# A change to a kernel

A Trainium2 kernel in Tile. Each change is traced through the code before it is run; then its result is given, and at the end why.

## The inputs

From the reference program:

~~~python
kernel_name = 'mk_gnn_resnorm_d1_gnn_128_8f17db'
def setup_inputs(seed: int = 0):
    np.random.seed(seed)
    _w = jnp.asarray
    def _rec_inputs():
        import jax
        import jax.numpy as jnp
        _gk = jax.random.key(seed)
        x = -0.0008691 + 1 * jax.random.normal(jax.random.fold_in(_gk, 1), (50000, 128), jnp.float32)
        _s = jax.random.randint(jax.random.fold_in(_gk, 2), (800000,), 0, 50000, jnp.int32)
        _d = jax.random.randint(jax.random.fold_in(_gk, 3), (800000,), 0, 50000, jnp.int32)
        _loop = jnp.arange(50000, dtype=jnp.int32)
        src = jnp.concatenate([_s, _d, _loop])
        dst = jnp.concatenate([_d, _s, _loop])
        _o = jnp.argsort(dst, stable=True)
        src = src[_o]
        dst = dst[_o]
        edge_type_2 = jax.random.randint(jax.random.fold_in(_gk, 12), (1650000,), 0, 2, jnp.int32)
        return x, src, dst, edge_type_2
    x, src, dst, edge_type_2 = _rec_inputs()
    def _L0_gnn_setup():
        import jax, jax.numpy as jnp
        import numpy as np
        IN_DIM = 128
        OUT_DIM = 128
        N_NODES = 10000
        N_EDGES = 640000
        key = jax.random.key(seed)
        ks = jax.random.split(key, 9)
        X = jax.random.normal(ks[0], (N_NODES, IN_DIM), dtype=jnp.float32)
        edge_index = jax.random.randint(ks[1], (2, N_EDGES), 0, N_NODES, dtype=jnp.int64)
        edge_types = jax.random.randint(ks[2], (N_EDGES,), 0, 2, dtype=jnp.int64)
        s = 1.0 / np.sqrt(IN_DIM)
        W_data = jax.random.uniform(ks[3], (OUT_DIM, IN_DIM), minval=-s, maxval=s, dtype=jnp.float32)
        b_data = jax.random.uniform(ks[4], (OUT_DIM,), minval=-s, maxval=s, dtype=jnp.float32)
        W_control = jax.random.uniform(ks[5], (OUT_DIM, IN_DIM), minval=-s, maxval=s, dtype=jnp.float32)
        b_control = jax.random.uniform(ks[6], (OUT_DIM,), minval=-s, maxval=s, dtype=jnp.float32)
        W_self = jax.random.uniform(ks[7], (OUT_DIM, IN_DIM), minval=-s, maxval=s, dtype=jnp.float32)
        b_self = jax.random.uniform(ks[8], (OUT_DIM,), minval=-s, maxval=s, dtype=jnp.float32)
        return {'X': X, 'edge_index': edge_index, 'edge_types': edge_types, 'W_data': W_data, 'b_data': b_data, 'W_control': W_control, 'b_control': b_control, 'W_self': W_self, 'b_self': b_self}
    _L0_gnn_all = _L0_gnn_setup()
    _L0_gnn_in = {k: v for k, v in _L0_gnn_all.items() if k in ('W_data', 'b_data', 'W_control', 'b_control', 'W_self', 'b_self', )}
    del _L0_gnn_all
    return {
        "x": x,
        "src": src,
        "dst": dst,
        "edge_type_2": edge_type_2,
        "L0_gnn_W_data": _L0_gnn_in["W_data"],
        "L0_gnn_b_data": _L0_gnn_in["b_data"],
        "L0_gnn_W_control": _L0_gnn_in["W_control"],
        "L0_gnn_b_control": _L0_gnn_in["b_control"],
        "L0_gnn_W_self": _L0_gnn_in["W_self"],
        "L0_gnn_b_self": _L0_gnn_in["b_self"],
    }
~~~

## The kernel

This version passes the check below. Parts that the changes do not touch are left out, as marked.

~~~python
import numpy as np
from contextlib import ExitStack
import concourse.bacc as bacc
import concourse.bass as bass
import concourse.tile as tile
from concourse import mybir
from concourse._compat import with_exitstack
from concourse.bass_utils import run_bass_kernel_spmd
from concourse.masks import make_identity
F32 = mybir.dt.float32
BF16 = mybir.dt.bfloat16
I32 = mybir.dt.int32
AF = mybir.ActivationFunctionType
ALU = mybir.AluOpType
AX = mybir.AxisListType
SP = mybir.EngineType.SP
DVE = mybir.EngineType.DVE
ACT = mybir.EngineType.Activation
N = 50000
D = 128
E = 1650000
P = 128
EPS = 1e-5
CH = 128
DST_PAD = 65536
R = 7
W = 36
Q = 4
B = 128
# ... lines 30 to 36 stand in the diff
LAST = REST - (RCH - 1) * CH
assert RCH <= C
GB = 10
# ... lines 40 to 45 stand in the diff
EPAD = NCH * CH
BIG = 16384.0
NB = 125
BLOCKS = N // NB
G = 8
BGROUPS = BLOCKS // G
QB = -(-BLOCKS // P)
assert NB * BLOCKS == N and G * BGROUPS == BLOCKS and (QB * P) % G == 0 and NCH < BIG
# ... lines 54 to 79 stand in the diff
    nc.sync.dma_start(first_i.rearrange("p b q -> p (b q)"), row_bcast(dst_first))
    base = keep.tile([P, BL, 1], F32, name="base")
    nc.vector.tensor_scalar(base, first_i[:, :, 0:1], 0.0, float(N - B), op0=ALU.max, op1=ALU.min)
    nc.vector.memset(base[:, 0:1, :], 0.0)
    nc.vector.memset(base[:, NBLK - 1:, :], float(N - B))
    begin = keep.tile([P, BL, Q], F32, name="begin")
    nc.vector.tensor_tensor(begin, first_i, base.to_broadcast([P, BL, Q]), op=ALU.subtract)
    nc.vector.tensor_scalar(begin, begin, 0.0, float(B - W), op0=ALU.max, op1=ALU.min)
    place_i = keep.tile([1, BL, Q], I32, name="place_i")
    nc.vector.tensor_copy(place_i, begin[0:1, :, :])
    nc.vector.tensor_tensor(begin, begin, base.to_broadcast([P, BL, Q]), op=ALU.add)
    base_i = keep.tile([1, BL], I32, name="base_i")
    nc.vector.tensor_copy(base_i, base[0:1, :, 0])
    shift = keep.tile([1, NBLK], F32, name="shift")
    nc.vector.memset(shift, 0.0)
    nc.vector.tensor_tensor(shift[:, 1:], base[0:1, 1:NBLK, 0], base[0:1, :NBLK - 1, 0], op=ALU.subtract)
    shift_i = keep.tile([1, NBLK], I32, name="shift_i")
    nc.vector.tensor_scalar(shift_i, shift, 0.0, float(B), op0=ALU.max, op1=ALU.min)
# ... lines 98 to 105 stand in the diff
        nc.vector.memset(to_row[:, t, t:t + 1], 1.0)
    bias = keep.tile([3, D], F32, name="bias")
    for i, b in enumerate((c["b_data"], c["b_ctrl"], c["b_self"])):
        nc.scalar.dma_start(bias[i:i + 1, :], row_bcast(b, 1))
    RING = 3
    sums = [keep.tile([P, 3, 2 * B], F32, name=f"sums{i}") for i in range(RING)]
    for t in sums:
# ... lines 113 to 140 stand in the diff
                              skip_runtime_bounds_check_because="it was clamped to this")
    def window(b):
        at = base_of(b)
        xw = stp.tile([B, D], F32, name="xw", bufs=5)
        nc.sync.dma_start(xw, x[bass.ds(at, B), :])
        xT = stp.tile([P, B], F32, name="xT", bufs=5)
        nc.sync.dma_start(xT, x_t[:, bass.ds(at, B)])
# ... lines 148 to 158 stand in the diff
        cnt = ohp.tile([P, Q, 2 * W], BF16, name="cnt")
        with nc.allow_low_precision(reason="whole numbers up to R + 1"):
            whole = [q for q in range(Q) if len(chunks_of(b, q)) == R]
            n = len(whole)
            nc.vector.tensor_reduce(cnt[:, :n, :], ohs[b][:, :n * R, :].rearrange("p (q r) w -> p q w r", r=R),
                                    AX.X, ALU.add)
            for q in steps_of(b):
                if q not in whole:
                    k = chunks_of(b, q)
                    nc.vector.tensor_reduce(cnt[:, q, :], ohs[b][:, k[0]:k[-1] + 1, :].rearrange("p r w -> p w r"),
                                            AX.X, ALU.add)
        cnts[b] = cnt
    SHARE = X // 2
    TURN = SHARE // Q
    RANGE = dict(min_val=0, max_val=N - 1, skip_runtime_bounds_check_because="a node's number")
    def single_rows(b, q):
        if q == 0:
            ys[b] = stp.tile([X, D], F32, name="yx", bufs=AHEAD + 2)
        g, i = divmod(b, GB)
        both = []
# ... lines 179 to 185 stand in the diff
                dma.dma_start(ys[b][row:row + 1, :], x[bass.ds(node, 1), :])
    def products(b, q):
        g, i = divmod(b, GB)
        acc = ps.tile([P, 3, W], F32, name="acc")
        ks = chunks_of(b, q)
        for k in ks:
            if k == C:
                r, y = X, ys.pop(b)
            else:
                r = LAST if b == NBLK - 1 and k == RCH - 1 else P
# ... lines 196 to 202 stand in the diff
            nc.tensor.matmul(acc[:, 2, :], to_row[:, t, :], cnts[b][:, q, t * W:(t + 1) * W],
                             start=t == 0, stop=t == 1)
        accs[b, q] = acc
    def add(b, q):
        at = nc.values_load(place_i[0:1, b, q:q + 1], engines=[DVE], min_val=0, max_val=B - W,
                            skip_runtime_bounds_check_because="it was clamped to this")
        part = sums[b % RING][:, :, bass.ds(at, W)]
        nc.vector.tensor_tensor(part, accs.pop((b, q)), part, op=ALU.add)
    def take_over(b):
        at = nc.values_load(shift_i[0:1, b:b + 1], engines=[ACT], min_val=0, max_val=B,
                            skip_runtime_bounds_check_because="it was clamped to this")
        nc.scalar.copy(sums[b % RING][:, :, :B], sums[(b - 1) % RING][:, :, bass.ds(at, B)])
    def layer(b):
        a = sums[b % RING]
        po = ps_o.tile([B, D], F32, name="po")
        nc.tensor.matmul(po, xTs.pop(b), c["wselfT"], start=True, stop=False)
        nc.tensor.matmul(po, a[0:3, 2, :B], bias, start=False, stop=False)
        for t in range(2):
            nc.tensor.matmul(po, a[:, t, :B], c["wmsgT"][:, t * D:(t + 1) * D], start=False, stop=t == 1)
        pos[b] = po
    def moments(b):
        h = stp.tile([B, D], F32, name="h")
        nc.vector.scalar_tensor_tensor(h, pos.pop(b), 0.0, xws.pop(b), op0=ALU.max, op1=ALU.add)
        st = stp.tile([B, 6], F32, name="st")
        nc.vector.bn_stats(st, h)
        mv = stp.tile([B, 2], F32, name="mv")
        nc.vector.bn_aggr(mv, st)
        sd = stp.tile([B, 1], F32, name="sd")
        nc.scalar.activation(sd, mv[:, 1:2], AF.Sqrt, bias=c["eps"][:B, :])
        hs[b], mvs[b], sds[b] = h, mv, sd
    def store(b):
        mv = mvs.pop(b)
        rstd = stp.tile([B, 1], F32, name="rstd")
        nc.vector.reciprocal(rstd, sds.pop(b))
        o = stp.tile([B, D], F32, name="o")
# ... lines 238 to 243 stand in the diff
        for b in range(3):
            window(b)
# ... lines 246 to 267 stand in the diff
                    moments(b - 1)
                if q == 0 and b + AHEAD < NBLK:
# ... lines 270 to 285 stand in the diff
    nc.vector.tensor_reduce(gap[:, 0:1], shift, AX.X, ALU.min)
    nc.vector.tensor_reduce(gap[:, 1:2], shift, AX.X, ALU.max)
# ... lines 288 to 298 stand in the diff
    nc.vector.tensor_copy(c["bad"], total)
def general(ctx, tc, c, x, src, dst, etype, out):
    nc = tc.nc
    ident, eps, wmsgT, wselfT = c["ident"], c["eps"], c["wmsgT"], c["wselfT"]
    const = ctx.enter_context(tc.tile_pool(name="gen", bufs=1))
    dram = ctx.enter_context(tc.tile_pool(name="dram", bufs=1, space=bass.MemoryType.DRAM))
    table = dram.tile([N, 2 * D], F32, name="table")
    cext = dram.tile([2, NCH], F32, name="cext")
    bounds = dram.tile([2, QB * P], I32, name="bounds")
    node = const.tile([P, NB], F32, name="node")
    nc.gpsimd.iota(node, pattern=[[1, NB]], base=0, channel_multiplier=0,
                   allow_small_or_imprecise_dtypes=True)
    base = const.tile([P, BLOCKS], F32, name="base")
    nc.gpsimd.iota(base, pattern=[[NB, BLOCKS]], base=0, channel_multiplier=0,
                   allow_small_or_imprecise_dtypes=True)
    bmsg = const.tile([P, 2, D], F32, name="bmsg")
    bself = const.tile([P, D], F32, name="bself")
    nc.sync.dma_start(bmsg[:, 0, :], row_bcast(c["b_data"]))
    nc.sync.dma_start(bmsg[:, 1, :], row_bcast(c["b_ctrl"]))
    nc.sync.dma_start(bself, row_bcast(c["b_self"]))
    first_t = const.tile([1, QB * P], I32, name="first_t")
    last_t = const.tile([1, QB * P], I32, name="last_t")
    most_t = const.tile([1, QB * P // G], I32, name="most_t")
    with tc.tile_pool(name="tab", bufs=2) as tab, \
            tc.tile_pool(name="rng", bufs=2) as rng, \
            tc.tile_pool(name="rng1", bufs=1) as rng1, \
            tc.tile_pool(name="tab_ps", bufs=2, space=bass.MemoryType.PSUM) as tab_ps:
        cmm = rng1.tile([P, 2, CPP], F32, name="cmm")
        dst_c = dst.rearrange("(p c e) -> p c e", p=P, e=CH)
        PART = 26
        for c0 in range(0, CPP, PART):
            c1 = min(c0 + PART, CPP)
            d_sb = rng.tile([P, PART, CH], I32, name="d_sb")
            nc.scalar.dma_start(d_sb[:, :c1 - c0, :], dst_c[:, c0:c1, :])
            nc.vector.tensor_reduce(cmm[:, 0, c0:c1], d_sb[:, :c1 - c0, :], AX.X, ALU.min)
            nc.vector.tensor_reduce(cmm[:, 1, c0:c1], d_sb[:, :c1 - c0, :], AX.X, ALU.max)
        nc.scalar.dma_start(cext.rearrange("m (p c) -> p m c", p=P), cmm)
        lo = rng1.tile([P, QB], F32, name="lo")
        hi = rng1.tile([P, QB], F32, name="hi")
        nc.gpsimd.iota(lo, pattern=[[P * NB, QB]], base=0, channel_multiplier=NB,
                       allow_small_or_imprecise_dtypes=True)
        nc.vector.tensor_scalar(hi, lo, float(NB), None, op0=ALU.add)
        PIECES = 8
        W = NCH // PIECES
        part_f = rng1.tile([P, QB, PIECES], F32, name="part_f")
        part_l = rng1.tile([P, QB, PIECES], F32, name="part_l")
        for i in range(PIECES):
            ext = rng.tile([P, 2, W], F32, name="ext")
            for m in range(2):
                nc.scalar.dma_start(ext[:, m, :], row_bcast(cext[m, i * W:(i + 1) * W]))
            num_f = rng.tile([P, W], F32, name="num_f")
            nc.gpsimd.iota(num_f, pattern=[[1, W]], base=i * W - int(BIG), channel_multiplier=0,
                           allow_small_or_imprecise_dtypes=True)
            num_l = rng.tile([P, W], F32, name="num_l")
            nc.gpsimd.iota(num_l, pattern=[[1, W]], base=i * W + 1, channel_multiplier=0,
                           allow_small_or_imprecise_dtypes=True)
            for q in range(QB):
                s_f = rng.tile([P, W], F32, name="s_f")
                nc.vector.scalar_tensor_tensor(s_f, ext[:, 1, :], lo[:, q:q + 1], num_f,
                                               op0=ALU.is_ge, op1=ALU.mult)
                nc.vector.tensor_reduce(part_f[:, q, i:i + 1], s_f, AX.X, ALU.min)
                s_l = rng.tile([P, W], F32, name="s_l")
                nc.vector.scalar_tensor_tensor(s_l, ext[:, 0, :], hi[:, q:q + 1], num_l,
                                               op0=ALU.is_lt, op1=ALU.mult)
                nc.vector.tensor_reduce(part_l[:, q, i:i + 1], s_l, AX.X, ALU.max)
        fl = rng1.tile([P, 2, QB], F32, name="fl")
        nc.vector.tensor_reduce(fl[:, 0, :], part_f, AX.X, ALU.min)
        nc.vector.tensor_reduce(fl[:, 1, :], part_l, AX.X, ALU.max)
        fl_i = rng1.tile([P, 2, QB], I32, name="fl_i")
        nc.vector.tensor_scalar(fl_i[:, 0, :], fl[:, 0, :], BIG, None, op0=ALU.add)
        nc.vector.tensor_copy(fl_i[:, 1, :], fl[:, 1, :])
        with nc.allow_non_contiguous_dma(reason="a few numbers"):
            for m in range(2):
                nc.scalar.dma_start(bounds[m].rearrange("(q p) -> p q", p=P), fl_i[:, m, :])
        nc.scalar.dma_start(first_t, bounds[0:1, :])
        nc.scalar.dma_start(last_t, bounds[1:2, :])
        span = rng1.tile([1, QB * P], F32, name="span")
        nc.vector.tensor_tensor(span, last_t, first_t, op=ALU.subtract)
        nc.vector.tensor_reduce(most_t, span.rearrange("o (g j) -> o g j", j=G), AX.X, ALU.max)
        J = 10
        rows = P * J
        def messages(x_sb, y_sb, np_, js):
            for j0 in range(0, js, 2):
# ... lines 382 to 386 left out
                nc.scalar.copy(xT[:, :n, :np_], pt[:, :n, :np_])
                py = tab_ps.tile([P, 2, 2 * D], F32, name="py")
                for j in range(n):
                    nc.tensor.matmul(py[:np_, j, :], xT[:, j, :np_], wmsgT, start=True, stop=True)
                    nc.vector.tensor_tensor(y_sb[:np_, j0 + j, :], py[:np_, j, :],
                                            bmsg[:np_].rearrange("p t d -> p (t d)"), op=ALU.add)
        for r0 in range(0, N, rows):
            n = min(rows, N - r0)
            np_, js = (P, J) if n == rows else (n, 1)
# ... lines 396 to 404 left out
    grp = ctx.enter_context(tc.tile_pool(name="grp", bufs=2))
    idxp = ctx.enter_context(tc.tile_pool(name="idxp", bufs=G))
    ohp = ctx.enter_context(tc.tile_pool(name="ohp", bufs=2))
    gat = ctx.enter_context(tc.tile_pool(name="gat", bufs=2 * U))
    ps = ctx.enter_context(tc.tile_pool(name="ps", bufs=2, space=bass.MemoryType.PSUM))
    ps_t = ctx.enter_context(tc.tile_pool(name="ps_t", bufs=2, space=bass.MemoryType.PSUM))
    CHUNK_OK = "the search for it gives no other number"
    def unit(first, lo_col, acc_ps, started):
        def load(ap, name):
            t = idxp.tile([P, U], I32, name=name)
            nc.sync.dma_start(t, ap[bass.ds(first * CH, U * CH)].rearrange("(p k) -> p k", k=U))
            return t
        s, t, d = load(src, "s"), load(etype, "t"), load(dst, "d")
        ctl = idxp.tile([P, U], F32, name="ctl")
        nc.vector.tensor_scalar(ctl, t, 0.0, None, op0=ALU.not_equal)
        idx = idxp.tile([P, U], I32, name="idx")
        nc.vector.scalar_tensor_tensor(idx, s, 2.0, ctl, op0=ALU.mult, op1=ALU.add)
        rel = idxp.tile([P, U], F32, name="rel")
        nc.vector.tensor_scalar(rel, d, lo_col, None, op0=ALU.subtract)
        oh = ohp.tile([P, U, NB], F32, name="oh")
        nc.vector.tensor_tensor(oh, rel[:, :, None].to_broadcast([P, U, NB]),
                                node[:, None, :].to_broadcast([P, U, NB]), op=ALU.is_equal)
        for k in range(U):
            y = gat.tile([P, D], F32, name="y")
            nc.gpsimd.indirect_dma_start(
                out=y, out_offset=None, in_=table_rows,
                in_offset=bass.IndirectOffsetOnAxis(ap=idx[:, k:k + 1], axis=0))
            nc.tensor.matmul(acc_ps, oh[:, k, :], y, start=not started and k == 0, stop=k == U - 1)
    with tc.For_i(0, BGROUPS, 1) as g:
        x_g = grp.tile([NB, G, D], F32, name="x_g")
        nc.scalar.dma_start(x_g, x[bass.ds(g * (G * NB), G * NB), :].rearrange("(j p) d -> p j d", p=NB))
        lo_g = grp.tile([P, G], F32, name="lo_g")
        nc.vector.tensor_copy(lo_g, base[:, bass.ds(g * G, G)])
        acc = grp.tile([NB, G, D], F32, name="acc")
        for j in range(G):
            first = nc.values_load(first_t[0:1, bass.ds(g * G + j, 1)], engines=[SP], min_val=0,
                                   max_val=NCH - U, skip_runtime_bounds_check_because=CHUNK_OK)
            px = ps_t.tile([P, NB], F32, name="px")
            nc.tensor.transpose(px, x_g[:, j, :], ident[:NB, :NB])
            xT_b = grp.tile([P, NB], F32, name="xT_b")
            nc.scalar.copy(xT_b, px)
            pa = ps.tile([NB, D], F32, name="pa")
            nc.tensor.matmul(pa, xT_b, wselfT, start=True, stop=False)
            unit(first, lo_g[:, j:j + 1], pa, True)
            nc.vector.tensor_tensor(acc[:, j, :], pa, bself[:NB, :], op=ALU.add)
        most = nc.values_load(most_t[0:1, bass.ds(g, 1)], min_val=-NCH, max_val=NCH,
                              skip_runtime_bounds_check_because=CHUNK_OK)
        with tc.If(most > U):
            with tc.For_i(0, G, 1) as j:
                lo_j = grp.tile([P, 1], F32, name="lo_j")
                nc.vector.tensor_copy(lo_j, lo_g[:, bass.ds(j, 1)])
                b = g * G + j
                f = nc.values_load(first_t[0:1, bass.ds(b, 1)], min_val=0, max_val=NCH - U,
                                   skip_runtime_bounds_check_because=CHUNK_OK)
                e = nc.values_load(last_t[0:1, bass.ds(b, 1)], min_val=0, max_val=NCH - U,
                                   skip_runtime_bounds_check_because=CHUNK_OK)
                with tc.For_i(f + U, e, U) as c:
                    pr = ps.tile([NB, D], F32, name="pr")
                    c = nc.s_assert_within(c, 0, NCH - U, skip_runtime_bounds_check_because=CHUNK_OK)
                    unit(c, lo_j, pr, False)
                    nc.vector.tensor_tensor(acc[:, bass.ds(j, 1), :], acc[:, bass.ds(j, 1), :],
                                            pr[:, None, :], op=ALU.add)
        h = grp.tile([NB, G, D], F32, name="h")
        nc.vector.scalar_tensor_tensor(h, acc, 0.0, x_g, op0=ALU.max, op1=ALU.add)
        mv = grp.tile([NB, G, 2], F32, name="mv")
        for j in range(G):
            st = grp.tile([NB, 6], F32, name="st")
            nc.vector.bn_stats(st, h[:, j, :])
            nc.vector.bn_aggr(mv[:, j, :], st)
        sd = grp.tile([NB, G], F32, name="sd")
        nc.scalar.activation(sd, mv[:, :, 1], AF.Sqrt, bias=eps[:NB, :])
        rstd = grp.tile([NB, G], F32, name="rstd")
        nc.vector.reciprocal(rstd, sd)
        o = grp.tile([NB, G, D], F32, name="o")
        for j in range(G):
            nc.vector.tensor_scalar(o[:, j, :], h[:, j, :], mv[:, j, 0:1], rstd[:, j:j + 1],
                                    op0=ALU.subtract, op1=ALU.mult)
        nc.sync.dma_start(out[bass.ds(g * (G * NB), G * NB), :].rearrange("(j p) d -> p j d", p=NB), o)
@with_exitstack
def gnn_resnorm(
    ctx: ExitStack,
    tc: tile.TileContext,
    x: bass.AP,
    x_t: bass.AP,
# ... lines 489 to 494 stand in the diff
    dst: bass.AP,
    etype: bass.AP,
    w_data: bass.AP,
    b_data: bass.AP,
    w_ctrl: bass.AP,
    b_ctrl: bass.AP,
    w_self: bass.AP,
    b_self: bass.AP,
    out: bass.AP,
):
    nc = tc.nc
    const = ctx.enter_context(tc.tile_pool(name="const", bufs=1))
    ident = const.tile([P, P], F32, name="ident")
    make_identity(nc, ident)
    eps = const.tile([P, 1], F32, name="eps")
    nc.vector.memset(eps, EPS)
    wmsgT = const.tile([P, 2 * D], F32, name="wmsgT")
    wselfT = const.tile([P, D], F32, name="wselfT")
    with tc.tile_pool(name="wts", bufs=2) as wts, \
            tc.tile_pool(name="wts_ps", bufs=2, space=bass.MemoryType.PSUM) as wts_ps:
        for w, o in ((w_data, wmsgT[:, :D]), (w_ctrl, wmsgT[:, D:]), (w_self, wselfT)):
            w_sb = wts.tile([P, D], F32, name="w_sb")
            nc.scalar.dma_start(w_sb, w)
            pw = wts_ps.tile([P, D], F32, name="pw")
            nc.tensor.transpose(pw, w_sb, ident)
            nc.scalar.copy(o, pw)
    bad = const.tile([1, 1], I32, name="bad")
# ... lines 522 to 530 stand in the diff
_FLOATS = ["x", "L0_gnn_W_data", "L0_gnn_b_data", "L0_gnn_W_control", "L0_gnn_b_control",
           "L0_gnn_W_self", "L0_gnn_b_self"]
def kernel(**inputs):
    arrays = {k: np.ascontiguousarray(inputs[k], dtype=np.float32) for k in _FLOATS}
    for k, pad in (("src", 0), ("dst", DST_PAD), ("edge_type_2", 0)):
# ... lines 536 to 555 stand in the diff
    r = run_bass_kernel_spmd(nc, [{f"in_{k}": a for k, a in arrays.items()}], core_ids=[0])
    return r.results[0]["out_0"]
~~~

## The check

Each version is built for the chip and then run in the instruction-level simulator with its race detector on. The run must end, and the outputs must be finite and agree with the reference within bounds. A version can fail by a data race, a semaphore race, a deadlock, NaN or inf, wrong values, a read of memory that it has not written, or a refusal by the build. The simulator fills memory that was never written with NaN and refuses most reads of bytes that still belong to an earlier tile. Tile gives a tile its slot at its first write; tiles of one tag take their slots in the order in which the code first writes them, while other ready work may be reordered; a deadlock over slots is found when the kernel is built. The race detector takes semaphore waits and drains, with what follows from them, as order. Queue order serves between TensorE's matmuls and transposes, except in the row-tile case below; on another engine it does not order a compute instruction's write after an earlier compute instruction's read, whatever the distance. It also counts as data races, when nothing orders them, two engines on one PSUM bank and 32-partition quadrant, reads included; two matmuls from different row tiles of one tiling mode into one bank and quadrant; and two Pool instructions in which different Q7 cores both read or both write the same 16 partitions, the cores being counted from each operand's start partition. A wait on an engine's compute instruction covers its earlier compute instructions. Most reads of SBUF or PSUM bytes last written under another tensor's name are refused, padding included.

## Change 1, to the kernel above

~~~diff
--- before.py
+++ after.py
@@ -30,7 +30,8 @@
 C = R * Q
 X = 96
 C1 = C + 1
-BE = C * CH + X
+F = 22
+BE = C * CH + Q * F + X
 NBLK = -(-E // BE)
 REST = E - (NBLK - 1) * BE
 RCH = -(-REST // CH)
@@ -40,6 +41,8 @@
 GROUPS = -(-NBLK // GB)
 GC = GB * C1
 AHEAD = 2
+RAHEAD = 5
+LOOP = 1024.0
 U = 35
 CPP = -(-(-(-E // CH) + U) // P)
 NCH = CPP * P
@@ -54,26 +57,38 @@
 TBL = GROUPS * GB
 def row_bcast(ap, n=P):
     return bass.AP(tensor=ap.tensor, offset=ap.offset, ap=[[0, n], *ap.ap])
-def straight(ctx, tc, c, x, x_t, src_t, dst_t, etype_t, src_x, dst_first, out):
+def straight(ctx, tc, c, x, x_t, src_t, dst_t, etype_t, src_f, dst_f, etype_f, src_x, dst_first, out):
     nc = tc.nc
     keep = ctx.enter_context(tc.tile_pool(name="keep", bufs=1))
     keep_ps = ctx.enter_context(tc.tile_pool(name="keep_ps", bufs=1, space=bass.MemoryType.PSUM))
     eds = ctx.enter_context(tc.tile_pool(name="eds", bufs=2))
     ohp = ctx.enter_context(tc.tile_pool(name="ohp", bufs=AHEAD + 1))
     gat = ctx.enter_context(tc.tile_pool(name="gat", bufs=70))
+    fil = ctx.enter_context(tc.tile_pool(name="fil", bufs=2))
     stp = ctx.enter_context(tc.tile_pool(name="stp", bufs=3))
     ps = ctx.enter_context(tc.tile_pool(name="ps", bufs=4, space=bass.MemoryType.PSUM))
-    ps_o = ctx.enter_context(tc.tile_pool(name="ps_o", bufs=2, space=bass.MemoryType.PSUM))
-    idx_g, d_g, t_g, one_g, col_g = {}, {}, {}, {}, {}
-    stats = keep.tile([P, 2, GROUPS], F32, name="stats")
+    ps_r = ctx.enter_context(tc.tile_pool(name="ps_r", bufs=1, space=bass.MemoryType.PSUM))
+    ps_l = ctx.enter_context(tc.tile_pool(name="ps_l", bufs=1, space=bass.MemoryType.PSUM))
+    ps_o = ctx.enter_context(tc.tile_pool(name="ps_o", bufs=1, space=bass.MemoryType.PSUM))
+    loads = {}
+    col_g, rk_g, v_g, cb_g, one_g = {}, {}, {}, {}, {}
+    stats = keep.tile([P, 2, 2, GROUPS], F32, name="stats")
+    loops = keep.tile([P, GROUPS], F32, name="loops")
+    one_s = {}
     def load_edges(g):
         t = eds.tile([1, GB * X], I32, name="one_g")
         nc.sync.dma_start(t, src_x[None, g * GB * X:(g + 1) * GB * X])
-        one_g[g] = t
-        for name, a, of in (("idx_g", src_t, idx_g), ("d_g", dst_t, d_g), ("t_g", etype_t, t_g)):
-            t = eds.tile([P, GC], I32, name=name)
-            nc.sync.dma_start(t, a[:, g * GC:(g + 1) * GC])
-            of[g] = t
+        one_s[g] = t
+        loads[g] = {}
+        for name, a in (("s", src_t), ("d", dst_t), ("t", etype_t)):
+            t = eds.tile([P, GB, C1], I32, name=name, bufs=1)
+            nc.sync.dma_start(t.rearrange("p b c -> p (b c)"), a[:, g * GC:(g + 1) * GC])
+            loads[g][name] = t
+        for name, a in (("sf", src_f), ("df", dst_f), ("tf", etype_f)):
+            t = eds.tile([P, GB, Q, F], I32, name=name, bufs=1)
+            nc.sync.dma_start(t.rearrange("p b q f -> p (b q f)"),
+                              row_bcast(a[g * GB * Q * F:(g + 1) * GB * Q * F]))
+            loads[g][name] = t
     load_edges(0)
     BL = TBL
     first_i = keep.tile([P, BL, Q], I32, name="first_i")
@@ -98,8 +113,23 @@
     num = keep.tile([P, 2 * W], F32, name="num")
     nc.gpsimd.iota(num, pattern=[[1, 2 * W]], base=0, channel_multiplier=0,
                    allow_small_or_imprecise_dtypes=True)
-    num_ps = keep_ps.tile([P, 2 * W], F32, name="num_ps")
+    FILL = Q * F + C
+    small = keep_ps.tile([P, 2 * W + F + 2 * FILL + 2], F32, name="small")
+    num_ps, rank_no_ps = small[:, :2 * W], small[:, 2 * W:2 * W + F]
+    lists = [small[:, 2 * W + F + i * FILL:][:, :FILL] for i in range(2)]
+    sums_at = [small[:Q * F, 2 * W + F + 2 * FILL + i:][:, :1] for i in range(2)]
     nc.vector.tensor_copy(num_ps, num)
+    ones_b = keep.tile([P, P], BF16, name="ones_b")
+    nc.vector.memset(ones_b, 1.0)
+    below = keep.tile([P, P], BF16, name="below")
+    nc.gpsimd.affine_select(out=below, in_=ones_b, pattern=[[1, P]], compare_op=ALU.is_gt, fill=0.0,
+                            base=0, channel_multiplier=-1)
+    rank_no = keep.tile([P, F], F32, name="rank_no")
+    nc.vector.tensor_scalar(rank_no, num[:, :F], -LOOP, None, op0=ALU.add)
+    nc.vector.tensor_copy(rank_no_ps, rank_no)
+    node_no = keep.tile([Q * F, 2 * P], F32, name="node_no")
+    nc.gpsimd.iota(node_no, pattern=[[1, 2 * P]], base=0, channel_multiplier=0,
+                   allow_small_or_imprecise_dtypes=True)
     to_row = keep.tile([P, 2, P], BF16, name="to_row")
     nc.vector.memset(to_row, 0.0)
     for t in range(2):
@@ -113,28 +143,133 @@
         nc.vector.memset(t, 0.0)
         nc.vector.memset(t[0:3, 2, :], 1.0)
         nc.vector.memset(t[0:2, 2, :], 0.0)
-    def columns(g):
-        d, t = d_g.pop(g), t_g.pop(g)
-        rel = eds.tile([P, GC], F32, name="rel")
-        first = begin[:, g * GB:(g + 1) * GB, :]
-        rel_b, d_b = (a.rearrange("p (b c) -> p b c", c=C1) for a in (rel, d))
-        nc.vector.tensor_tensor(rel_b[:, :, :C].rearrange("p b (q r) -> p b q r", r=R),
-                                d_b[:, :, :C].rearrange("p b (q r) -> p b q r", r=R),
-                                first[:, :, :, None].to_broadcast([P, GB, Q, R]), op=ALU.subtract)
-        nc.vector.tensor_tensor(rel_b[:, :, C:], d_b[:, :, C:], first[:, :, Q - 1:], op=ALU.subtract)
-        col = eds.tile([P, GC], F32, name="col_g")
+    def columns_of(d, t, first, name):
+        rel = eds.tile(list(d.shape), F32, name="rel" + name, bufs=1)
+        for r, a, f in first(rel, d):
+            nc.vector.tensor_tensor(r, a, f, op=ALU.subtract)
+        col = eds.tile(list(d.shape), F32, name="col" + name, bufs=1 if name else 2)
         nc.vector.tensor_scalar(col, t, 0.0, float(W), op0=ALU.not_equal, op1=ALU.mult)
         nc.vector.tensor_tensor(col, col, rel, op=ALU.add)
-        chk = eds.tile([P, GC], F32, name="chk")
+        return col, rel
+    def check(d, rel, at, name):
+        chk = eds.tile(list(d.shape), F32, name="chk" + name, bufs=1)
         nc.vector.scalar_tensor_tensor(chk, d, float(DST_PAD), rel, op0=ALU.is_lt, op1=ALU.mult)
-        nc.vector.tensor_reduce(stats[:, 0, g:g + 1], chk, AX.X, ALU.min)
-        nc.vector.tensor_reduce(stats[:, 1, g:g + 1], chk, AX.X, ALU.max)
-        col_g[g] = col
+        axes = AX.XY if len(d.shape) == 3 else AX.XYZ
+        nc.vector.tensor_reduce(at[0], chk, axes, ALU.min)
+        nc.vector.tensor_reduce(at[1], chk, axes, ALU.max)
+    def packed(src, col, name):
+        lim = eds.tile(list(col.shape), F32, name="lim" + name, bufs=1)
+        nc.vector.tensor_scalar(lim, col, 0.0, float(P - 1), op0=ALU.max, op1=ALU.min)
+        v = eds.tile(list(col.shape), F32, name="v" + name)
+        nc.vector.scalar_tensor_tensor(v, src, float(P), lim, op0=ALU.mult, op1=ALU.add)
+        return v
+    def columns(g):
+        a = loads.pop(g)
+        first = begin[:, g * GB:(g + 1) * GB, :]
+        steps = "p b (q r) -> p b q r"
+        def first_of(rel, d):
+            yield (rel[:, :, :C].rearrange(steps, r=R), d[:, :, :C].rearrange(steps, r=R),
+                   first[:, :, :, None].to_broadcast([P, GB, Q, R]))
+            yield rel[:, :, C:], d[:, :, C:], first[:, :, Q - 1:]
+        def first_of_f(rel, d):
+            yield rel, d, first[:, :, :, None].to_broadcast([P, GB, Q, F])
+        h = eds.tile([P, GB, Q, R + 1], BF16, name="h_loop", bufs=1)
+        nc.vector.memset(h, 0.0)
+        nc.vector.tensor_tensor(h[:, :, :, :R], a["s"][:, :, :C].rearrange(steps, r=R),
+                                a["d"][:, :, :C].rearrange(steps, r=R), op=ALU.is_equal)
+        rank = ps_r.tile([P, GB * Q, R + 1], F32, name="rank")
+        hs_ = h.rearrange("p b q r -> p (b q) r")
+        nc.tensor.matmul(rank, below, hs_, start=True, stop=False)
+        for r in range(R):
+            nc.tensor.matmul(rank[:, :, r + 1:], ones_b, hs_[:, :, r:r + 1].to_broadcast([P, GB * Q, R - r]),
+                             start=False, stop=r == R - 1)
+        col, rel = columns_of(a["d"], a["t"], first_of, "")
+        check(a["d"], rel, [stats[:, 0, m, g:g + 1] for m in range(2)], "")
+        col_f, rel_f = columns_of(a["df"], a["tf"], first_of_f, "_f")
+        check(a["df"], rel_f, [stats[:, 1, m, g:g + 1] for m in range(2)], "_f")
+        v = packed(a["s"], col, "")
+        v_f = packed(a["sf"], col_f, "_f")
+        cb = eds.tile([P, GB, C], F32, name="cb")
+        nc.vector.tensor_scalar(cb, a["t"][:, :, :C], 0.0, float(P), op0=ALU.not_equal, op1=ALU.mult)
+        nc.vector.tensor_tensor(cb, cb, a["d"][:, :, :C], op=ALU.add)
+        nc.vector.tensor_tensor(cb, cb, base[:, g * GB:(g + 1) * GB, :].to_broadcast([P, GB, C]), op=ALU.subtract)
+        rk = eds.tile([P, GB, C], F32, name="rk")
+        nc.vector.scalar_tensor_tensor(rk.rearrange(steps, r=R), h[:, :, :, :R], -LOOP,
+                                       rank.rearrange("p (b q) r -> p b q r", q=Q)[:, :, :, :R],
+                                       op0=ALU.mult, op1=ALU.add)
+        n = (min((g + 1) * GB, NBLK - 1) - g * GB) * Q
+        nc.vector.tensor_reduce(loops[:, g:g + 1], rank[:, :n, R:], AX.XY, ALU.min)
+        stay = eds.tile([P, GB, C], F32, name="stay")
+        nc.vector.scalar_tensor_tensor(stay, rk, F - LOOP, v[:, :, :C], op0=ALU.is_ge, op1=ALU.mult)
+        col_g[g], rk_g[g], v_g[g], cb_g[g], one_g[g] = col, rk, (stay, v_f), cb, a
+    def fill(b):
+        g, i = divmod(b, GB)
+        if i == 0:
+            columns(g)
+        if b == NBLK - 1:
+            idxs[b] = one_g[g]["s"][:, i, :]
+            return
+        stay, v_f = v_g[g]
+        two = lists[b % 2]
+        vf, cb = two[:, :Q * F], two[:, Q * F:]
+        nc.vector.tensor_copy(vf, v_f[:, i].rearrange("p q f -> p (q f)"))
+        nc.vector.tensor_copy(cb, cb_g[g][:, i, :])
+        m = fil.tile([P, C, F], F32, name="m")
+        nc.vector.tensor_tensor(m, rk_g[g][:, i, :, None].to_broadcast([P, C, F]),
+                                rank_no_ps[:, None, :].to_broadcast([P, C, F]), op=ALU.is_equal)
+        new = fil.tile([P, C, F], F32, name="new")
+        nc.vector.tensor_tensor(new.rearrange("p (q r) f -> p q r f", r=R), m.rearrange("p (q r) f -> p q r f", r=R),
+                                vf.rearrange("p (q f) -> p q f", f=F)[:, :, None, :].to_broadcast([P, Q, R, F]),
+                                op=ALU.mult)
+        v = fil.tile([P, C], F32, name="v_new")
+        nc.vector.tensor_reduce(v, new, AX.X, ALU.add)
+        vi = fil.tile([P, C], I32, name="vi")
+        nc.vector.tensor_tensor(vi, v, stay[:, i, :], op=ALU.add)
+        idx = fil.tile([P, C], I32, name="idx", bufs=RAHEAD + 2)
+        nc.vector.tensor_single_scalar(idx, vi, 7, op=ALU.logical_shift_right)
+        nc.vector.scalar_tensor_tensor(col_g[g][:, i, :C], idx, -float(P), vi, op0=ALU.mult, op1=ALU.add)
+        idxs[b] = idx
+        old = fil.tile([P, C, F], F32, name="old")
+        nc.vector.tensor_tensor(old, m, cb[:, :, None].to_broadcast([P, C, F]), op=ALU.mult)
+        by = fil.tile([P, Q, F], BF16, name="by")
+        with nc.allow_low_precision(reason="whole numbers below 256, one of them not 0"):
+            nc.vector.tensor_reduce(by, old.rearrange("p (q r) f -> p q f r", r=R), AX.X, ALU.add)
+        bys[b] = by
+    def left_out_columns(b):
+        if b < NBLK - 1:
+            pc = sums_at[b % 2]
+            nc.tensor.matmul(pc, bys.pop(b).rearrange("p q f -> p (q f)"), ones_b[:, 0:1], start=True, stop=True)
+            pcs[b] = pc
+    def left_out_matrix(b):
+        if b < NBLK - 1:
+            z = fil.tile([Q * F, 2, P], BF16, name="z")
+            at = fil.tile([Q * F, 1], F32, name="at")
+            nc.vector.tensor_copy(at, pcs.pop(b))
+            nc.vector.tensor_scalar(z.rearrange("p t n -> p (t n)"), node_no, at, None, op0=ALU.is_equal)
+            zs[b] = z
+    def left_out_numbers(b):
+        if b < NBLK - 1:
+            z = zs.pop(b)
+            pl = ps_l.tile([P, 3, P], F32, name="pl")
+            nc.tensor.matmul(pl[:, :2, :].rearrange("p t n -> p (t n)"), ones_b[:Q * F, :],
+                             z.rearrange("p t n -> p (t n)"), start=True, stop=True)
+            for t in range(2):
+                nc.tensor.matmul(pl[:, 2, :], to_row[:Q * F, t, :], z[:, t, :], start=t == 0, stop=t == 1)
+            pls[b] = pl
+    def left_out_rows(b):
+        if b < NBLK - 1:
+            rows = pls[b][:, :2, :B]
+            nc.vector.tensor_tensor(rows, rows, xTs[b][:, None, :].to_broadcast([P, 2, B]), op=ALU.mult)
+    def add_left_out(b):
+        if b < NBLK - 1:
+            part = sums[b % RING][:, :, :B]
+            nc.vector.tensor_tensor(part, pls.pop(b)[:, :, :B], part, op=ALU.add)
     def chunks_of(b, q):
         n = C1 if b < NBLK - 1 else RCH if b < NBLK else 0
         return range(q * R, max(q * R, min((q + 1) * R if q < Q - 1 else C1, n)))
     def steps_of(b):
         return [q for q in range(Q) if len(chunks_of(b, q))]
+    idxs, bys, pcs, zs, pls = {}, {}, {}, {}, {}
     ohs, cnts, ys, accs, xws, xTs, pos, hs, mvs, sds = {}, {}, {}, {}, {}, {}, {}, {}, {}, {}
     def base_of(b):
         return nc.values_load(base_i[0:1, b:b + 1], engines=[SP], min_val=0, max_val=N - B,
@@ -148,11 +283,9 @@
         xws[b], xTs[b] = xw, xT
     def onehot(b):
         g, i = divmod(b, GB)
-        if i == 0:
-            columns(g)
         n = C1 if b < NBLK - 1 else RCH
         oh = ohp.tile([P, C1, 2 * W], F32, name="oh")
-        nc.vector.tensor_tensor(oh[:, :n, :], col_g[g][:, i * C1:i * C1 + n, None].to_broadcast([P, n, 2 * W]),
+        nc.vector.tensor_tensor(oh[:, :n, :], col_g[g][:, i, :n, None].to_broadcast([P, n, 2 * W]),
                                 num_ps[:, None, :].to_broadcast([P, n, 2 * W]), op=ALU.is_equal)
         ohs[b] = oh
     def counts(b):
@@ -179,7 +312,7 @@
         for j, (eng, dma) in enumerate(((SP, nc.sync), (ACT, nc.scalar))):
             at = j * SHARE + q * TURN
             _, nodes = nc.values_load_multi_w_load_instructions(
-                one_g[g][0:1, i * X + at:i * X + at + TURN], engines=[eng], **RANGE)
+                one_s[g][0:1, i * X + at:i * X + at + TURN], engines=[eng], **RANGE)
             both.append([(dma, at + k, node) for k, node in enumerate(nodes)])
         for pair in zip(*both):
             for dma, row, node in pair:
@@ -196,7 +329,7 @@
                 y = gat.tile([P, D], F32, name="y")
                 nc.gpsimd.indirect_dma_start(
                     out=y[:r], out_offset=None, in_=x,
-                    in_offset=bass.IndirectOffsetOnAxis(ap=idx_g[g][:r, i * C1 + k:i * C1 + k + 1], axis=0))
+                    in_offset=bass.IndirectOffsetOnAxis(ap=idxs[b][:r, k:k + 1], axis=0))
             nc.tensor.matmul(acc[:, :2, :].rearrange("p t w -> p (t w)"), y[:r], ohs[b][:r, k, :],
                              start=k == ks[0], stop=k == ks[-1])
         for t in range(2):
@@ -238,6 +371,8 @@
         nc.vector.tensor_scalar(o, hs.pop(b), mv[:, 0:1], rstd, op0=ALU.subtract, op1=ALU.mult)
         nc.sync.dma_start(out[bass.ds(base_of(b), B), :], o)
     with tc.manual_schedule():
+        for b in range(RAHEAD):
+            fill(b)
         for b in range(AHEAD):
             onehot(b)
             counts(b)
@@ -246,22 +381,35 @@
         for b in range(AHEAD):
             for q in range(Q):
                 single_rows(b, q)
+        left_out_columns(0)
+        left_out_matrix(0)
+        left_out_numbers(0)
+        left_out_rows(0)
+        for b in range(1, RAHEAD):
+            left_out_columns(b)
+            left_out_matrix(b)
         for b in range(NBLK + 1):
             if b + 3 < NBLK:
                 window(b + 3)
             g, i = divmod(b, GB)
-            if i == GB // 2 and g + 1 < GROUPS:
+            if i == 1 and g + 1 < GROUPS:
                 load_edges(g + 1)
             if b > 0:
                 add(b - 1, steps_of(b - 1)[-1])
                 if b < NBLK:
                     take_over(b)
+            if b < NBLK:
+                add_left_out(b)
             qs = steps_of(b)
             for q in range(Q):
                 if q in qs:
                     products(b, q)
                 if q == 0 and b > 0:
                     layer(b - 1)
+                if q == 1:
+                    left_out_numbers(b + 1)
+                if q == 3:
+                    left_out_columns(b + RAHEAD)
                 if q in qs[:-1]:
                     add(b, q)
                 if q == 0 and b > 0:
@@ -270,16 +418,25 @@
                     onehot(b + AHEAD)
                 if q == 1 and b > 0:
                     store(b - 1)
+                if q == 1 and b + AHEAD < NBLK:
+                    counts(b + AHEAD)
+                if q == 2:
+                    left_out_rows(b + 1)
+                    if b + RAHEAD < NBLK:
+                        fill(b + RAHEAD)
+                if q == 3:
+                    left_out_matrix(b + RAHEAD)
                 if b + AHEAD < NBLK - 1:
                     single_rows(b + AHEAD, q)
-                if q == 1 and b + AHEAD < NBLK:
-                    counts(b + AHEAD)
     ones = keep.tile([P, 1], F32, name="ones")
     nc.vector.memset(ones, 1.0)
     mm = keep.tile([P, 2], F32, name="mm")
-    nc.vector.tensor_reduce(mm[:, 0:1], stats[:, 0, :], AX.X, ALU.min)
-    nc.vector.tensor_reduce(mm[:, 1:2], stats[:, 1, :], AX.X, ALU.max)
-    bad = keep.tile([P, 2], F32, name="bad")
+    nc.vector.tensor_reduce(mm[:, 0:1], stats[:, :, 0, :], AX.XY, ALU.min)
+    nc.vector.tensor_reduce(mm[:, 1:2], stats[:, :, 1, :], AX.XY, ALU.max)
+    bad = keep.tile([P, 3], F32, name="bad")
+    least = keep.tile([P, 1], F32, name="least")
+    nc.vector.tensor_reduce(least, loops, AX.X, ALU.min)
+    nc.vector.tensor_scalar(bad[:, 2:3], least, float(F), None, op0=ALU.is_lt)
     nc.vector.tensor_scalar(bad[:, 0:1], mm[:, 0:1], 0.0, None, op0=ALU.is_lt)
     nc.vector.tensor_scalar(bad[:, 1:2], mm[:, 1:2], float(W), None, op0=ALU.is_ge)
     gap = keep.tile([1, 3], F32, name="gap")
@@ -288,11 +445,11 @@
     nc.vector.tensor_scalar(gap[:, 0:1], gap[:, 0:1], 0.0, None, op0=ALU.is_lt)
     nc.vector.tensor_scalar(gap[:, 1:2], gap[:, 1:2], float(B), None, op0=ALU.is_gt)
     pb = ps_o.tile([B, D], F32, name="po")
-    nc.tensor.matmul(pb[:2, 0:1], bad, ones, start=True, stop=True)
-    both = keep.tile([2, 1], F32, name="both")
-    nc.vector.tensor_copy(both, pb[:2, 0:1])
+    nc.tensor.matmul(pb[:3, 0:1], bad, ones, start=True, stop=True)
+    both = keep.tile([3, 1], F32, name="both")
+    nc.vector.tensor_copy(both, pb[:3, 0:1])
     pc = ps_o.tile([B, D], F32, name="po")
-    nc.tensor.matmul(pc[:1, 0:1], both, ones[:2, 0:1], start=True, stop=True)
+    nc.tensor.matmul(pc[:1, 0:1], both, ones[:3, 0:1], start=True, stop=True)
     nc.vector.tensor_copy(gap[:, 2:3], pc[:1, 0:1])
     total = keep.tile([1, 1], F32, name="total")
     nc.vector.tensor_reduce(total, gap, AX.X, ALU.add)
@@ -489,6 +646,9 @@
     src_t: bass.AP,
     dst_t: bass.AP,
     etype_t: bass.AP,
+    src_f: bass.AP,
+    dst_f: bass.AP,
+    etype_f: bass.AP,
     src_x: bass.AP,
     dst_first: bass.AP,
     src: bass.AP,
@@ -522,9 +682,10 @@
     c = dict(ident=ident, eps=eps, wmsgT=wmsgT, wselfT=wselfT, bad=bad,
              b_data=b_data, b_ctrl=b_ctrl, b_self=b_self)
     with ExitStack() as own:
-        straight(own, tc, c, x, x_t, src_t, dst_t, etype_t, src_x, dst_first, out)
+        straight(own, tc, c, x, x_t, src_t, dst_t, etype_t, src_f, dst_f, etype_f, src_x,
+                 dst_first, out)
     found = nc.values_load(bad, min_val=0, max_val=4 * P,
-                           skip_runtime_bounds_check_because="a count of at most 2 * P + 2")
+                           skip_runtime_bounds_check_because="a count of at most 3 * P + 2")
     with tc.If(found > 0):
         with ExitStack() as own:
             general(own, tc, c, x, src, dst, etype, out)
@@ -536,20 +697,30 @@
         a = np.asarray(inputs[k], dtype=np.int32)
         arrays[k] = np.pad(a, (0, EPAD - E), constant_values=pad)
         a = np.pad(a, (0, TBL * BE - E), constant_values=pad).reshape(TBL, BE)
+        step = R * CH + F
+        steps = a[:, :Q * step].reshape(TBL, Q, step)
         cols = np.full((TBL, C1 * CH), pad, np.int32)
-        cols[:, :BE] = a
+        cols[:, :C * CH] = steps[:, :, :R * CH].reshape(TBL, C * CH)
+        cols[:, C * CH:C * CH + X] = a[:, Q * step:]
+        fills = np.ascontiguousarray(steps[:, :, R * CH:])
+        firsts = steps[:, :, 0].copy()
+        cols[NBLK - 1] = a[NBLK - 1, :C1 * CH]
+        fills[NBLK - 1] = pad
+        firsts[NBLK - 1] = a[NBLK - 1, [q * R * CH for q in range(Q)]]
         arrays[k + "_t"] = np.ascontiguousarray(cols.reshape(TBL * C1, CH).T)
+        arrays[k + "_f"] = fills.reshape(-1)
         if k == "src":
-            arrays["src_x"] = np.ascontiguousarray(a[:, C * CH:].reshape(-1))
+            arrays["src_x"] = np.ascontiguousarray(a[:, Q * step:].reshape(-1))
         if k == "dst":
-            arrays["dst_first"] = np.ascontiguousarray(a[:, [q * R * CH for q in range(Q)]].reshape(-1))
+            arrays["dst_first"] = np.ascontiguousarray(firsts.reshape(-1))
     arrays["x_t"] = np.ascontiguousarray(arrays["x"].T)
     nc = bacc.Bacc("TRN2", target_bir_lowering=False, num_devices=1)
     ap = {k: nc.dram_tensor(f"in_{k}", a.shape, mybir.dt.from_np(a.dtype), kind="ExternalInput").ap()
           for k, a in arrays.items()}
     out = nc.dram_tensor("out_0", (N, D), F32, kind="ExternalOutput").ap()
     with tile.TileContext(nc) as tc:
-        gnn_resnorm(tc, ap["x"], ap["x_t"], ap["src_t"], ap["dst_t"], ap["edge_type_2_t"], ap["src_x"], ap["dst_first"], ap["src"],
+        gnn_resnorm(tc, ap["x"], ap["x_t"], ap["src_t"], ap["dst_t"], ap["edge_type_2_t"], ap["src_f"], ap["dst_f"],
+                    ap["edge_type_2_f"], ap["src_x"], ap["dst_first"], ap["src"],
                     ap["dst"], ap["edge_type_2"],
                     ap["L0_gnn_W_data"], ap["L0_gnn_b_data"], ap["L0_gnn_W_control"],
                     ap["L0_gnn_b_control"], ap["L0_gnn_W_self"], ap["L0_gnn_b_self"], out)
~~~

### Trace

1. The hunks, in the diff's order.
 - Constants: `F = 22`, `BE = C * CH + Q * F + X`, `RAHEAD = 5`, `LOOP = 1024.0`.
 - `straight`: new inputs `src_f`, `dst_f`, `etype_f`; pool `fil` with `bufs=2`; PSUM pools `ps_r`, `ps_l` with one slot each; `ps_o` down to 1; `load_edges` with single-slot tags.
 - `small` in `keep_ps` replaces `num_ps` and holds `rank_no_ps`, `lists` and `sums_at`. New constants are `ones_b`, `below`, `rank_no`, `node_no`.
 - `columns` is rewritten, with a rank matmul group. New are `fill` and the five `left_out_*`/`add_left_out` functions.
 - `onehot` and `products` read `col_g` and `idxs` in a new layout; `single_rows` reads `one_s`.
 - Under `tc.manual_schedule()`: a prologue of five `fill` calls, then `left_out_*` calls, and new calls in the block loop.
 - The tail gets a third `bad` column. The host packing splits each block into steps of 896 + 22 edges.

2. Sizes. BE = 3584 + 88 + 96 = 3768. NBLK = ceil(1650000 / 3768) = 438, because 437 * 3768 = 1646616. REST = 3384, RCH = 27, LAST = 3384 - 26 * 128 = 56, so `assert RCH <= C` holds. GROUPS = 44 and TBL = 440.

3. Do the PSUM banks fit? `small` has 72 + 22 + 2 * 116 + 2 = 328 words, one bank. `rank` has 40 * 8 = 320 words, one bank. `pl` has 384 words, one bank. `ps` takes 4 and `ps_o` takes 1. The sum is 1 + 4 + 1 + 1 + 1 = 8, exactly the eight banks.

4. Does SBUF fit? A rough sum per partition: `eds` about 58 KB, `fil` 17 KB, `ohp` 27 KB, `gat` 36 KB, `stp` over 10 KB, `keep` about 41 KB and constants 2 KB. That is near 191 KB, well over 5 KiB short of the roughly 208 KiB that the Trainium skill (SBUF) gives as usable.

5. Is the rank right? `below[k, m]` is 1 where m - k > 0, so the first matmul counts loops in earlier partitions of a chunk. Each r then adds chunk r's total to columns r+1..R. For r = 6 the output is `rank[:, :, 7:]` with R - r = 1 column, and the shapes agree. Only the first matmul has `start=True`, and it writes all 320 columns, so the later ones add. Column R holds the step's total, because `h` is 0 there.

6. Is the swap right? A loop edge of rank j has `rk` = j - 1024 and `rank_no` covers -1024..-1003, so 22 loops per step match. `stay` keeps `rk >= -1002`, the rest. A step of 896 edges holds about 27 loops, and `loops` guards the case below 22. `cb` is at most 128 + 127 = 255, exact in bf16. `z` compares against 0..255, and `pl` counts per node and type. The multiply by `xTs[b]` gives the loop messages. Row t of `pl[:, 2, :]` gets the counts through `to_row`. Its `start=True` clears the bits of a finished group only, so no data is lost. The arithmetic closes.

7. Are the operands legal? `m`, `new`, `old`, `rk`, `rows` and `part` each have at most one PSUM input on VectorE, and every VectorE write into PSUM is F32. No Pool instruction touches PSUM.

8. Which slots does the prologue ask for? `by = fil.tile([P, Q, F], BF16, name="by")` has no `bufs` of its own, so it has the pool's two, whereas `idx` was given `bufs=RAHEAD + 2`. The calls `for b in range(RAHEAD): fill(b)` write by(0), by(1), by(2), by(3), by(4). The only reader is the matmul in `left_out_columns(b)`, through `bys.pop(b)`. `left_out_columns(0)` is written after all five fills. Then by(2), the third tile, needs by(0)'s slot before by(0)'s reader has been reached.

9. Could the reader be let through ahead of by(2)? The matmul of `left_out_columns(0)` writes `sums_at[0]`, a slice of `small`. The fills b = 2..4 also write `lists` in `small` and read `cb` and `rank_no_ps` from it, all earlier in code order. Both engines are on one bank of one tensor, where Tile serializes the pair, so the matmul must follow `old` of fill(4), which reads `cb`.

10. `old` also has two slots. old(4) needs old(2) released, and old(2)'s reader is the reduce that writes by(2). The cycle is: by(2) waits for the matmul of block 0, that matmul waits for the read by old(4), and old(4) waits for by(2). Reordering ready work does not open it, and in a hand-ordered VectorE stream by(2) simply blocks fill(3) and everything behind it.

11. Do `z` tiles show the same shortage? `z = fil.tile([Q * F, 2, P], BF16, name="z")` has two slots too. The prologue writes z(0) and consumes it with `left_out_numbers(0)`, then writes z(1), z(2), z(3), z(4) in `for b in range(1, RAHEAD)`. z(3) needs z(1) back, whose reader `left_out_numbers(1)` stands at b = 0, q = 1 in the loop. That reader writes pl(1) in the single slot of `ps_l`, free only after `add_left_out(0)` on VectorE, issued behind z(3).

12. A middle trip: at b = 100, q = 3, `left_out_matrix(105)` writes z(105) while z(102), z(103) and z(104) still await `left_out_numbers`, which has reached only 101. Four live tiles against two slots again, so the shortage is in the steady state as well as in the prologue.

13. Other tags. `idx` has seven slots for blocks b to b+5, enough. `pl` with one slot: `left_out_numbers(b + 1)` at q = 1 follows `add_left_out(b)` at the head of trip b, enough. `s`, `d`, `t` with one slot: `columns(1)` runs at b = 5, q = 2, after `load_edges(1)` at b = 1, and group 0's reads ended in the prologue. `col` has two slots: `columns(2)` comes at b = 15, when group 0's last `onehot(9)` at b = 7 is past. `po` with one slot is read by `moments(b - 1)` before the next `layer`.

14. Reads before writes: `firsts`, `fills` and `cols` are all filled on the host, and block 437 keeps its old packing through `cols[NBLK - 1] = a[NBLK - 1, :C1 * CH]`. `xTs[b + 1]` is loaded by `window` before `left_out_rows(b + 1)`. The lines between the prologue's `window` calls are left out in part, but nothing printed in the diff frees `by` or `z` earlier.

15. Weighing. The numbers and banks close. Five `by` tiles are written before the first is read, with two slots, and the `z` tiles run four deep on two slots in every trip. This is met on every schedule and needs no data. The forecast is that the build finds a slot deadlock, first at by(2) in the prologue.

Verdict before the run: it deadlocks (chance of passing: 4 in 100).

### Result

The version deadlocked.

~~~text
DeadlockException: Deadlock detected!
Tile by_291 (needed by I-292, InstTensorReduce from kernel.py::236) is waiting for a slot of tag 'by' (without tag= or offset=, a tile's tag is its name) of pool 'fil' (bufs=2); all of that tag's slots are held by by_257, by_274.
Tile y_2309 (needed by I-2312, InstDMACopy from kernel.py::330) is waiting for a slot of tag 'y' (without tag= or offset=, a tile's tag is its name) of pool 'gat' (bufs=70); all of that tag's slots are held by y_1001, y_1006, y_1011, y_1016, y_1021, y_1110, y_1115, y_1120, y_1125, y_1130, y_1135, y_1140, y_1233, y_1238, y_1243, y_1248, y_1253, y_1258, y_1263, y_1367, y_1372, y_1377, y_1382, y_1387, y_1392, y_1397, y_1515, y_1520, y_1525, y_1530, y_1535, y_1540, y_1545, y_1647, y_1652, y_1657, y_1662, y_1667, y_1672, y_1677, y_1778, y_1783, y_1788, y_1793, y_1798, y_1803, y_1808, y_1912, y_1917 [cut]
If the tiles on a line above must be live at the same time, raise bufs= for their tag or give some of them another tag.
  line 721, in kernel: with tile.TileContext(nc) as tc:
~~~

## Trying a fix

Step 8 found this fault: `by_291` is by(2), while `by_257` and `by_274` are by(0) and by(1) in `fil` (bufs=2). The `y_2309` line, cut in print, follows from it. The prologue needs five `by` slots; step 12's `z` shortage needs four and is mended too.

~~~diff
--- before.py
+++ after.py
@@ -232,5 +232,5 @@
         old = fil.tile([P, C, F], F32, name="old")
         nc.vector.tensor_tensor(old, m, cb[:, :, None].to_broadcast([P, C, F]), op=ALU.mult)
-        by = fil.tile([P, Q, F], BF16, name="by")
+        by = fil.tile([P, Q, F], BF16, name="by", bufs=RAHEAD)
         with nc.allow_low_precision(reason="whole numbers below 256, one of them not 0"):
             nc.vector.tensor_reduce(by, old.rearrange("p (q r) f -> p q f r", r=R), AX.X, ALU.add)
@@ -243,5 +243,5 @@
     def left_out_matrix(b):
         if b < NBLK - 1:
-            z = fil.tile([Q * F, 2, P], BF16, name="z")
+            z = fil.tile([Q * F, 2, P], BF16, name="z", bufs=RAHEAD)
             at = fil.tile([Q * F, 1], F32, name="at")
             nc.vector.tensor_copy(at, pcs.pop(b))
~~~

Five `by` slots hold by(0) to by(4) until their matmuls; in the loop each `by` is read one step after its fill. Five `z` slots cover the four that wait. The added space is 3 * 192 + 3 * 512 = 2112 bytes per partition, a `by` slot being 176 bytes padded to 192, within step 4's room. The other tags recount as enough. The main risk is a fault in values or build rules of the large change that the deadlock hid; passing is likelier than not. Chance of passing: 77 in 100.

The patched version passed the check.

The run confirms that five slots each for `by` and `z` remove the deadlock in the simulator's check; the patched version was not run on a chip. The patch cures the fault and keeps the change whole; it gives up only SBUF space. No run tested the `z` hunk alone, so its need is not proven. Calling `left_out_columns(b)` alone in the prologue's fill loop would not do instead: `sums_at` has two places, so block 2's sums would replace block 0's before `left_out_matrix(0)` reads them.

## Why change 1 failed

The rule, from the message and the code: tiles that are live together may not outnumber their tag's slots, and a tag without its own `bufs` gets the pool's. A tile may wait for a reader that stands behind its own write in the code only if nothing that the reader needs waits in turn for that write. Here the reader needs the later fills' accesses to `small`, and these stand behind by(2) on VectorE. The kernel before the change had no `fil` pool, no `by` and no `z`, so nothing ran `RAHEAD` blocks ahead on two slots.

On a chip. The build stops while the instructions are being ordered, so no program exists and nothing reaches a chip.

The trace in hindsight. Step 8 decided it, and steps 9 and 10 show that no reordering helps.

Step 14 is false in "are left out in part": the prologue from `for b in range(3):` through the loop is printed in the kernel and the diff together.

Step 15 is false in "in every trip": `left_out_matrix` writes only for blocks below 437, so the `z` depth of four at that write holds for trips 0 to 431, not to 438.

The failing result settles `by` only. The `z` shortage of steps 11 and 12 was not run alone; the patched version does not have it, with five slots for at most four waiting tiles.

To carry over. When a change adds a prologue that produces several blocks ahead, count for each new tag the most tiles that are written and still wait for a reader at any point, in the prologue and in the loop, and compare with that tag's `bufs`, including the pool default where a neighbour tag has its own.
